# DLRM tower kernel: reordered start-up loads and dense transpose, split residual subtraction, and rescheduled gather pauses and tile-3 turns

A Trainium2 kernel in raw Bass, reviewed for correctness before it was run.

## The reference

~~~python
import numpy as np
import jax
import jax.numpy as jnp
def _softmax(x, axis=-1):
    return jax.nn.softmax(x, axis=axis)
def _gelu(x):
    return jax.nn.gelu(x, approximate=True)
def _silu(x):
    return jax.nn.silu(x)
def _sigmoid(x):
    return jax.nn.sigmoid(x)
def _layernorm(x, axis=-1, eps=1e-05):
    m = jnp.mean(x, axis=axis, keepdims=True)
    v = jnp.var(x, axis=axis, keepdims=True)
    return (x - m) / jnp.sqrt(v + eps)
def _scatter_add(tgt, idx, src, axis=0):
    return tgt.at[idx].add(src)
def _segment_sum(src, seg, n):
    return jax.ops.segment_sum(src, seg, n)
kernel_name = 'mk_dlrm_tower_d1_rec_r8_55998f'
def setup_inputs(seed: int=0):
    np.random.seed(seed)
    _w = jnp.asarray
    def _rec_inputs():
        import jax
        import jax.numpy as jnp
        _tk = jax.random.key(seed)
        ids = jnp.stack([jax.random.randint(jax.random.fold_in(_tk, 200 + f), (512,), 0, v, jnp.int32) for f, v in enumerate([125000, 1250, 1000, 12500, 1000, 12500, 1250, 1000, 1250, 1000, 1000, 12500, 1000, 1000, 12500, 1000, 1250, 12500, 1250, 12500, 1250, 1000, 1000, 1000, 1250, 1000])], axis=1)
        tbl_0 = 0.05 * jax.random.normal(jax.random.fold_in(_tk, 500 + 0), (125000, 128), jnp.float32)
        tbl_1 = 0.05 * jax.random.normal(jax.random.fold_in(_tk, 500 + 1), (1250, 128), jnp.float32)
        tbl_2 = 0.05 * jax.random.normal(jax.random.fold_in(_tk, 500 + 2), (1000, 128), jnp.float32)
        tbl_3 = 0.05 * jax.random.normal(jax.random.fold_in(_tk, 500 + 3), (12500, 128), jnp.float32)
        tbl_4 = 0.05 * jax.random.normal(jax.random.fold_in(_tk, 500 + 4), (1000, 128), jnp.float32)
        tbl_5 = 0.05 * jax.random.normal(jax.random.fold_in(_tk, 500 + 5), (12500, 128), jnp.float32)
        tbl_6 = 0.05 * jax.random.normal(jax.random.fold_in(_tk, 500 + 6), (1250, 128), jnp.float32)
        tbl_7 = 0.05 * jax.random.normal(jax.random.fold_in(_tk, 500 + 7), (1000, 128), jnp.float32)
        tbl_8 = 0.05 * jax.random.normal(jax.random.fold_in(_tk, 500 + 8), (1250, 128), jnp.float32)
        tbl_9 = 0.05 * jax.random.normal(jax.random.fold_in(_tk, 500 + 9), (1000, 128), jnp.float32)
        tbl_10 = 0.05 * jax.random.normal(jax.random.fold_in(_tk, 500 + 10), (1000, 128), jnp.float32)
        tbl_11 = 0.05 * jax.random.normal(jax.random.fold_in(_tk, 500 + 11), (12500, 128), jnp.float32)
        tbl_12 = 0.05 * jax.random.normal(jax.random.fold_in(_tk, 500 + 12), (1000, 128), jnp.float32)
        tbl_13 = 0.05 * jax.random.normal(jax.random.fold_in(_tk, 500 + 13), (1000, 128), jnp.float32)
        tbl_14 = 0.05 * jax.random.normal(jax.random.fold_in(_tk, 500 + 14), (12500, 128), jnp.float32)
        tbl_15 = 0.05 * jax.random.normal(jax.random.fold_in(_tk, 500 + 15), (1000, 128), jnp.float32)
        tbl_16 = 0.05 * jax.random.normal(jax.random.fold_in(_tk, 500 + 16), (1250, 128), jnp.float32)
        tbl_17 = 0.05 * jax.random.normal(jax.random.fold_in(_tk, 500 + 17), (12500, 128), jnp.float32)
        tbl_18 = 0.05 * jax.random.normal(jax.random.fold_in(_tk, 500 + 18), (1250, 128), jnp.float32)
        tbl_19 = 0.05 * jax.random.normal(jax.random.fold_in(_tk, 500 + 19), (12500, 128), jnp.float32)
        tbl_20 = 0.05 * jax.random.normal(jax.random.fold_in(_tk, 500 + 20), (1250, 128), jnp.float32)
        tbl_21 = 0.05 * jax.random.normal(jax.random.fold_in(_tk, 500 + 21), (1000, 128), jnp.float32)
        tbl_22 = 0.05 * jax.random.normal(jax.random.fold_in(_tk, 500 + 22), (1000, 128), jnp.float32)
        tbl_23 = 0.05 * jax.random.normal(jax.random.fold_in(_tk, 500 + 23), (1000, 128), jnp.float32)
        tbl_24 = 0.05 * jax.random.normal(jax.random.fold_in(_tk, 500 + 24), (1250, 128), jnp.float32)
        tbl_25 = 0.05 * jax.random.normal(jax.random.fold_in(_tk, 500 + 25), (1000, 128), jnp.float32)
        _rk = jax.random.fold_in(_tk, 7)
        r_dense_features = -0.000520686 + 1.00062 * jax.random.normal(jax.random.fold_in(_rk, 101), (512, 128), jnp.float32)
        W_top1 = 0.0405887 * jax.random.normal(jax.random.fold_in(_tk, 801), (607, 512), jnp.float32)
        W_top2 = 0.0441942 * jax.random.normal(jax.random.fold_in(_tk, 802), (512, 256), jnp.float32)
        W_top3 = 0.0625 * jax.random.normal(jax.random.fold_in(_tk, 803), (256, 1), jnp.float32)
        b_top1 = jnp.zeros((512,), jnp.float32)
        b_top2 = jnp.zeros((256,), jnp.float32)
        return (r_dense_features, ids, tbl_0, tbl_1, tbl_2, tbl_3, tbl_4, tbl_5, tbl_6, tbl_7, tbl_8, tbl_9, tbl_10, tbl_11, tbl_12, tbl_13, tbl_14, tbl_15, tbl_16, tbl_17, tbl_18, tbl_19, tbl_20, tbl_21, tbl_22, tbl_23, tbl_24, tbl_25, W_top1, b_top1, W_top2, b_top2, W_top3)
    r_dense_features, ids, tbl_0, tbl_1, tbl_2, tbl_3, tbl_4, tbl_5, tbl_6, tbl_7, tbl_8, tbl_9, tbl_10, tbl_11, tbl_12, tbl_13, tbl_14, tbl_15, tbl_16, tbl_17, tbl_18, tbl_19, tbl_20, tbl_21, tbl_22, tbl_23, tbl_24, tbl_25, W_top1, b_top1, W_top2, b_top2, W_top3 = _rec_inputs()
    def _L0_rec_setup():
        import jax, jax.numpy as jnp
        import numpy as np
        F = 26
        N = F + 1
        _TRIU_I, _TRIU_J = np.triu_indices(N, k=1)
        key = jax.random.key(seed)
        k1, k2 = jax.random.split(key)
        B, D = (2048, 128)
        dense_features = jax.random.normal(k1, (B, D), dtype=jnp.float32)
        sparse_features = jax.random.normal(k2, (B, F, D), dtype=jnp.float32)
        return {'dense_features': dense_features, 'sparse_features': sparse_features}
    _L0_rec_all = _L0_rec_setup()
    _L0_rec_in = {k: v for k, v in _L0_rec_all.items() if k in ()}
    del _L0_rec_all
    return {'r_dense_features': r_dense_features, 'ids': ids, 'tbl_0': tbl_0, 'tbl_1': tbl_1, 'tbl_2': tbl_2, 'tbl_3': tbl_3, 'tbl_4': tbl_4, 'tbl_5': tbl_5, 'tbl_6': tbl_6, 'tbl_7': tbl_7, 'tbl_8': tbl_8, 'tbl_9': tbl_9, 'tbl_10': tbl_10, 'tbl_11': tbl_11, 'tbl_12': tbl_12, 'tbl_13': tbl_13, 'tbl_14': tbl_14, 'tbl_15': tbl_15, 'tbl_16': tbl_16, 'tbl_17': tbl_17, 'tbl_18': tbl_18, 'tbl_19': tbl_19, 'tbl_20': tbl_20, 'tbl_21': tbl_21, 'tbl_22': tbl_22, 'tbl_23': tbl_23, 'tbl_24': tbl_24, 'tbl_25': tbl_25, 'W_top1': W_top1, 'b_top1': b_top1, 'W_top2': W_top2, 'b_top2': b_top2, 'W_top3': W_top3}
def reference(r_dense_features, ids, tbl_0, tbl_1, tbl_2, tbl_3, tbl_4, tbl_5, tbl_6, tbl_7, tbl_8, tbl_9, tbl_10, tbl_11, tbl_12, tbl_13, tbl_14, tbl_15, tbl_16, tbl_17, tbl_18, tbl_19, tbl_20, tbl_21, tbl_22, tbl_23, tbl_24, tbl_25, W_top1, b_top1, W_top2, b_top2, W_top3):
    import jax
    import jax.numpy as jnp
    def _L0_rec_ref(dense_features, sparse_features):
        import jax, jax.numpy as jnp
        import numpy as np
        F = 26
        N = F + 1
        _TRIU_I, _TRIU_J = np.triu_indices(N, k=1)
        combined = jnp.concatenate([dense_features[:, None, :], sparse_features], axis=1)
        interactions = jnp.einsum('bnd,bmd->bnm', combined, combined)
        interactions_flat = interactions[:, _TRIU_I, _TRIU_J]
        return jnp.concatenate([dense_features, interactions_flat], axis=1)
    e = jnp.stack([tbl_0[ids[:, 0]], tbl_1[ids[:, 1]], tbl_2[ids[:, 2]], tbl_3[ids[:, 3]], tbl_4[ids[:, 4]], tbl_5[ids[:, 5]], tbl_6[ids[:, 6]], tbl_7[ids[:, 7]], tbl_8[ids[:, 8]], tbl_9[ids[:, 9]], tbl_10[ids[:, 10]], tbl_11[ids[:, 11]], tbl_12[ids[:, 12]], tbl_13[ids[:, 13]], tbl_14[ids[:, 14]], tbl_15[ids[:, 15]], tbl_16[ids[:, 16]], tbl_17[ids[:, 17]], tbl_18[ids[:, 18]], tbl_19[ids[:, 19]], tbl_20[ids[:, 20]], tbl_21[ids[:, 21]], tbl_22[ids[:, 22]], tbl_23[ids[:, 23]], tbl_24[ids[:, 24]], tbl_25[ids[:, 25]]], axis=1)
    z = _L0_rec_ref(r_dense_features, e)
    z = z.reshape(z.shape[0], -1)
    h = jnp.concatenate([z, r_dense_features], axis=1)
    h = jnp.maximum(h @ W_top1 + b_top1, 0.0)
    h = jnp.maximum(h @ W_top2 + b_top2, 0.0)
    y = h @ W_top3
    return y
_drawn_inputs = setup_inputs
def setup_inputs(seed=0):
    import zlib
    import numpy as np
    out = dict(_drawn_inputs(seed))
    spreads = {'b_top1': (0.0, 0.1), 'b_top2': (0.0, 0.1)}
    factors = {}
    for name, (base, spread) in spreads.items():
        noise = np.random.default_rng([zlib.crc32(name.encode()), seed]).standard_normal(out[name].shape)
        drawn = base * np.exp(spread * noise) if base else spread * noise
        out[name] = jnp.asarray(drawn.astype(out[name].dtype))
    for name, factor in factors.items():
        out[name] = (out[name] * factor).astype(out[name].dtype)
    return out
~~~

## The kernel before

This version passed the check below.

~~~python
from contextlib import ExitStack
import concourse.bass as bass
import numpy as np
from concourse import mybir
F32 = mybir.dt.float32
F32R = mybir.dt.float32r
I32 = mybir.dt.int32
U32 = mybir.dt.uint32
ALU = mybir.AluOpType
ACT = mybir.ActivationFunctionType
P = 128
BATCH = 512
TILES = BATCH // P
DIM = 128
NUM_TABLES = 26
NODES = NUM_TABLES + 1
SLOTS = 32
QUAD = 32
TABLE_ROWS = [125000, 1250, 1000, 12500, 1000, 12500, 1250, 1000, 1250, 1000, 1000, 12500, 1000,
              1000, 12500, 1000, 1250, 12500, 1250, 12500, 1250, 1000, 1000, 1000, 1250, 1000]
FULL_CHUNKS = 8
ACT_CHUNK = FULL_CHUNKS - 1
LONG_CHUNKS = 2
NUM_PICKED = 14
PAIRS = NUM_PICKED // 2
SHORT_ROWS = P * FULL_CHUNKS
BY_ROWS = sorted((f for f, rows in enumerate(TABLE_ROWS) if rows <= P * (FULL_CHUNKS + LONG_CHUNKS)),
                 key=lambda f: TABLE_ROWS[f])[:NUM_PICKED]
LONG = [f for f in BY_ROWS if TABLE_ROWS[f] > SHORT_ROWS]
PICKED = LONG + [f for f in BY_ROWS if f not in LONG]
PASSES = []
for pair in range(PAIRS):
    if 2 * pair < len(LONG):
        PASSES.append((pair, SHORT_ROWS, LONG_CHUNKS, True, False))
        PASSES.append((pair, 0, FULL_CHUNKS, False, True))
    else:
        PASSES.append((pair, 0, FULL_CHUNKS, True, True))
NP = len(PASSES)
CHUNKS_OF = [n for _, _, n, _, _ in PASSES]
DVE_CHUNKS = [min(n, ACT_CHUNK) for n in CHUNKS_OF]
ACT_CHUNKS = [n - d for n, d in zip(CHUNKS_OF, DVE_CHUNKS)]
CHUNKS_BEFORE = [sum(CHUNKS_OF[:p]) for p in range(NP + 1)]
DVE_BEFORE = [sum(DVE_CHUNKS[:p]) for p in range(NP + 1)]
ACT_BEFORE = [sum(ACT_CHUNKS[:p]) for p in range(NP + 1)]
LAST_PASS = [max(p for p in range(NP) if PASSES[p][0] == pair) for pair in range(PAIRS)]
FIRST_PASS = [min(p for p in range(NP) if PASSES[p][0] == pair) for pair in range(PAIRS)]
GATHERED = [f for f in range(NUM_TABLES) if f not in PICKED]
NODE_AT = [0] + [1 + f for f in PICKED + GATHERED]
FIRST_GATHERED = 1 + NUM_PICKED
IDS_RING = 2
PASS_RING = 3
TABLE_RING = 2 * PASS_RING
GROUPS = [range(s, min(s + 4, len(GATHERED))) for s in range(0, len(GATHERED), 4)]
NG = len(GROUPS)
GATHER_RING = 3
PICK_TURNS = {NP - 3: [(0, 0)], NP - 2: [(0, 1)], NP - 1: [(0, 2), (1, 0)]}
PAUSES = {(3, 2): 1}
LANDED_FIRST = [(3, 0), (3, 1)]
LO_AFTER = [[0], [1, 2]] + [[p + 1] for p in range(2, NP - 1)] + [[]]
def raw_slot(p):
    return 2 * ((p - NP) % PASS_RING)
def last_use(p, c):
    for q in range(p - 1, -1, -1):
        if c < CHUNKS_OF[q]:
            return CHUNKS_BEFORE[q] + c + 1
    return None
IN_COLUMNS = np.arange(P).reshape(2, 2, QUAD).transpose(0, 2, 1).reshape(P)
REPEATS = [0, 1, 9]
SLOT_NODE = list(range(NODES)) + REPEATS
LAYERS = [[(30, 23), (30, 19), (30, 5), (28, 1)],
          [(8, 2), (10, 7), (15, 11), (19, 15)]]
CHUNKS = 4
BIAS_QUAD, BIAS_ROW = 3, P - 1
H1, H2 = 512, 256
K1, K2 = H1 // P, H2 // P
H1_ACT = 3
PARTS = [(0, QUAD // 2), (QUAD // 2, QUAD)]
def pair_rows():
    held = {}
    for quads in LAYERS:
        for q, (rows, c0) in enumerate(quads):
            for k in range(CHUNKS):
                for r in range(rows):
                    held[QUAD * q + r, k] = (SLOT_NODE[r], c0 + k)
    at = {}
    for place, (i, c) in held.items():
        if i != c:
            at[min(i, c), max(i, c)] = place
    assert len(at) == NODES * (NODES - 1) // 2
    out = []
    for (i, c), (part, chunk) in at.items():
        a, b = sorted((NODE_AT[i], NODE_AT[c]))
        out.append((part, chunk, DIM + a * NODES - a * (a + 1) // 2 + (b - a - 1)))
    return out
def mover(t, g):
    return ["scalar", "scalar", "vector"][g] if t == 0 else ["scalar", "vector"][g % 2]
def moved_count(engine, tile, group):
    return sum(mover(t, g) == engine for t in range(tile + 1) for g in range(NG)
               if (t, g) <= (tile, group))
def pieces_of(t):
    return PARTS if t == 0 else [(0, QUAD)]
def pieces_before(t):
    return sum(len(pieces_of(u)) for u in range(t))
def build(nc, dense, ids, ids_picked, picked_tables, tables, w1, w2, w3, b2, out):
    with ExitStack() as ctx:
        def sb(name, shape, dt=F32):
            return ctx.enter_context(nc.sbuf_tensor(name, shape, dt))
        def psum(name, shape):
            return ctx.enter_context(nc.psum_tensor(name, shape, F32))
        def sem(name):
            return ctx.enter_context(nc.semaphore(name))
        ids_sb = sb("ids_sb", [P, TILES, NUM_TABLES], I32)
        ids_row = sb("ids_row", [P, IDS_RING, 2, BATCH], I32)
        dense_sb = sb("dense_sb", [P, TILES, DIM])
        w2_sb = sb("w2_sb", [P, K1, H2])
        w3_sb = sb("w3_sb", [P, K2])
        b2_sb = sb("b2_sb", [P, K2])
        identity = sb("identity", [P, P])
        row_number = {0: sb("row_number", [P, FULL_CHUNKS]), SHORT_ROWS: sb("row_number_long", [P, LONG_CHUNKS])}
        minus_row = sb("minus_row", [P, FULL_CHUNKS])
        distance = sb("distance", [P, 2, BATCH])
        table_raw = sb("table_raw", [P, TABLE_RING, FULL_CHUNKS, DIM])
        table_hi = sb("table_hi", [P, 2, 2, FULL_CHUNKS, DIM], F32R)
        table_lo = sb("table_lo", [P, 2, 2, FULL_CHUNKS, DIM], F32R)
        onehot = sb("onehot", [P, FULL_CHUNKS, 2, BATCH], F32R)
        w1_slots = table_raw[:, 0:3].rearrange("p s c d -> p (s c d)")
        w1_sb = w1_slots.rearrange("p (c o) -> p c o", o=H1)
        rows = sb("rows", [P, GATHER_RING, len(GATHERED), DIM])
        dense_t = sb("dense_t", [DIM, BATCH])
        cols = sb("cols", [DIM, BATCH, SLOTS])
        z = sb("z", [P, 2, CHUNKS, P])
        h1 = sb("h1", [P, 2, K1, P])
        h2 = sb("h2", [P, 2, K2, P])
        y_sb = sb("y_sb", [1, BATCH])
        dots_ps = psum("dots_ps", [P, QUAD, 2, SLOTS])
        acc_ps = [psum("acc_ps0", [P, 512]), psum("acc_ps1", [P, 512])]
        turn_ps = [psum("turn_ps0", [P, 4, P]), psum("turn_ps1", [P, 4, P])]
        spare = [dots_ps[:, 8 * i:8 * (i + 1)].rearrange("p b e c -> p (b e c)") for i in range(2)]
        def picked_ps(pair):
            return [acc_ps[0][:], acc_ps[1][:]] if (PAIRS - 1 - pair) % 2 == 0 else spare
        def h1_ps(o):
            return acc_ps[0][:, o * P:(o + 1) * P] if o < H1_ACT else acc_ps[1][:, 0:P]
        def h2_ps(t, o):
            if t >= TILES - 2:
                return turn_ps[o][:, 0, :]
            return acc_ps[0][:, 3 * P:4 * P] if o == 0 else acc_ps[1][:, P:2 * P]
        def y_ps(t):
            return turn_ps[1][0:1, 1, :] if t >= TILES - 2 else acc_ps[1][0:1, 2 * P:3 * P]
        ids_in = sem("ids_in")
        ids_row_in = [sem(f"ids_row_in{i}") for i in range(IDS_RING)]
        dense_in = sem("dense_in")
        w1_in = sem("w1_in")
        w2_in = sem("w2_in")
        small_in = sem("small_in")
        table_in = [sem(f"table_in{i}") for i in range(TABLE_RING)]
        rows_in = [[sem(f"rows_in{t}_{g}") for g in range(NG)] for t in range(TILES)]
        ones_ready = sem("ones_ready")
        identity_ready = sem("identity_ready")
        numbers_ready = sem("numbers_ready")
        cleared = sem("cleared")
        hi_ready = sem("hi_ready")
        lo_ready = sem("lo_ready")
        onehot_ready = {"scalar": sem("onehot_ready_act"), "vector": sem("onehot_ready_dve")}
        distance_ready = sem("distance_ready")
        hi_used = sem("hi_used")
        chunk_done = sem("chunk_done")
        last_done = sem("last_done")
        picked_moved = sem("picked_moved")
        first_moved = sem("first_moved")
        rest_moved = sem("rest_moved")
        dense_turned = sem("dense_turned")
        dense_moved = sem("dense_moved")
        turned = sem("turned")
        turned_moved = {"scalar": sem("turned_moved_act"), "vector": sem("turned_moved_dve")}
        dots_done = sem("dots_done")
        under_moved = {"scalar": sem("under_moved_act"), "vector": sem("under_moved_dve")}
        z_ready = {"scalar": sem("z_ready_act"), "vector": sem("z_ready_dve")}
        w1_folded = sem("w1_folded")
        layer1_done = sem("layer1_done")
        h1_ready = {"scalar": sem("h1_ready_act"), "vector": sem("h1_ready_dve")}
        layer2_done = sem("layer2_done")
        h2_ready = {"scalar": sem("h2_ready_act"), "vector": sem("h2_ready_dve")}
        layer3_done = sem("layer3_done")
        y_moved = sem("y_moved")
        out_done = sem("out_done")
        block = ctx.enter_context(nc.Block())
        @block.sync
        def _(sp):
            def load_ids_row(pair):
                src = ids_picked[pair:pair + 1].to_broadcast([P, 2, BATCH])
                sp.dma_start(ids_row[:, pair % IDS_RING], src).then_inc(ids_row_in[pair % IDS_RING], 16)
            def load_tables(p):
                n = CHUNKS_OF[p]
                for i in range(2):
                    slot = raw_slot(p) + i
                    r0 = 2 * P * CHUNKS_BEFORE[p] + i * P * n
                    src = picked_tables[r0:r0 + P * n].rearrange("(p c) d -> p c d", c=n)
                    sp.dma_start(table_raw[:, slot, 0:n], src).then_inc(table_in[slot], 16)
            for p in range(PASS_RING):
                if PASSES[p][3] and PASSES[p][0] < IDS_RING:
                    load_ids_row(PASSES[p][0])
                load_tables(p)
            sp.dma_start(w2_sb[:], w2.rearrange("(k p) o -> p k o", p=P)).then_inc(w2_in, 16)
            sp.dma_start(w3_sb[:], w3).then_inc(small_in, 16)
            sp.dma_start(b2_sb[:], b2).then_inc(small_in, 16)
            for pair in range(IDS_RING, PAIRS):
                p = FIRST_PASS[pair]
                if p >= PASS_RING:
                    sp.wait_ge(lo_ready, p - PASS_RING + 1)
                    load_tables(p)
                last = LAST_PASS[pair - IDS_RING]
                sp.wait_ge(onehot_ready["vector"], DVE_BEFORE[last + 1])
                sp.wait_ge(onehot_ready["scalar"], ACT_BEFORE[last + 1])
                load_ids_row(pair)
            sp.wait_ge(lo_ready, NP - 1)
            sp.dma_start(w1_sb, w1).then_inc(w1_in, 16)
            sp.wait_ge(y_moved, TILES)
            sp.dma_start(out.rearrange("(o b) c -> o (b c)", o=1), y_sb[:]).then_inc(out_done, 16)
            sp.wait_ge(out_done, 16)
        @block.gpsimd
        def _(pool):
            nc.gpsimd.iota(row_number[0][:], pattern=[[1, FULL_CHUNKS]], base=0, channel_multiplier=FULL_CHUNKS,
                           allow_small_or_imprecise_dtypes=True).then_inc(numbers_ready, 1)
            nc.gpsimd.iota(row_number[SHORT_ROWS][:], pattern=[[1, LONG_CHUNKS]], base=SHORT_ROWS,
                           channel_multiplier=LONG_CHUNKS,
                           allow_small_or_imprecise_dtypes=True).then_inc(numbers_ready, 1)
            nc.gpsimd.iota(minus_row[:], pattern=[[-1, FULL_CHUNKS]], base=0, channel_multiplier=-FULL_CHUNKS,
                           allow_small_or_imprecise_dtypes=True).then_inc(numbers_ready, 1)
            nc.gpsimd.memset(identity[:], 1.0).then_inc(ones_ready, 1)
            pool.wait_ge(ones_ready, 1)
            nc.gpsimd.affine_select(out=identity[:], in_=identity[:], compare_op=ALU.is_equal, fill=0.0,
                                    base=0, pattern=[[-1, P]],
                                    channel_multiplier=1).then_inc(identity_ready, 1)
            pool.wait_ge(ids_in, 16)
            for t in range(TILES):
                for g, group in enumerate(GROUPS):
                    if t >= GATHER_RING:
                        pool.wait_ge(turned, (t - GATHER_RING) * NG + g + 1)
                    if (t, g) in PAUSES:
                        pool.wait_ge(dots_done, 2 * (PAUSES[t, g] + 1))
                    for n in group:
                        f = GATHERED[n]
                        index = bass.IndirectOffsetOnAxis(ap=ids_sb[:, t, f:f + 1].bitcast(U32), axis=0)
                        nc.gpsimd.indirect_dma_start(rows[:, t % GATHER_RING, n, :], None, tables[f][:, :],
                                                     index).then_inc(rows_in[t][g], 16)
        def move_turned(engine, wait_ge, copy, t, g):
            if t >= TILES or mover(t, g) != engine:
                return
            wait_ge(turned, t * NG + g + 1)
            n0, n1 = FIRST_GATHERED + GROUPS[g][0], FIRST_GATHERED + GROUPS[g][-1] + 1
            bank = turn_ps[(1 + t * NG + g) % 2]
            copy(cols[:, t * P:(t + 1) * P, n0:n1].rearrange("d b n -> d n b"),
                 bank[:, 0:n1 - n0, :]).then_inc(turned_moved[engine], 1)
        def move_columns(copy, t, s, samples, layer):
            b0, b1 = samples
            for q, (rows_of, c0) in enumerate(LAYERS[layer]):
                src = dots_ps[QUAD * s:QUAD * s + rows_of, b0:b1, s % 2, c0 - 1:c0 - 1 + CHUNKS]
                last = copy(z[QUAD * q:QUAD * q + rows_of, t % 2, :, QUAD * s + b0:QUAD * s + b1],
                            src.rearrange("i b c -> i c b"))
            return last
        def move_under(engine, wait_ge, copy, t, i, s):
            wait_ge(dots_done, 2 * t + (i + 1 if len(pieces_of(t)) == 2 else 2))
            if t >= 2:
                wait_ge(layer1_done, 2 * (t - 1))
            if t == 0:
                wait_ge(cleared, 2)
            move_columns(copy, t, s, pieces_of(t)[i], 0).then_inc(under_moved[engine], 1)
        def move_over(engine, wait_ge, copy, t, i, s):
            wait_ge(under_moved[engine], 2 * (pieces_before(t) + i) + s // 2 + 1)
            move_columns(copy, t, s, pieces_of(t)[i], 1).then_inc(z_ready[engine], 1)
        @block.scalar
        def _(act):
            act.dma_start(ids_sb[:], ids).then_inc(ids_in, 16)
            act.dma_start(dense_sb[:], dense.rearrange("(t p) d -> p t d", p=P)).then_inc(dense_in, 16)
            def copy(dst, src):
                return nc.scalar.activation(dst, src, ACT.Copy)
            def split_hi(p):
                n = CHUNKS_OF[p]
                if p >= 2:
                    act.wait_ge(hi_used, p - 1)
                    act.wait_ge(lo_ready, p - 1)
                for i in range(2):
                    slot = raw_slot(p) + i
                    act.wait_ge(table_in[slot], 16 * (p // PASS_RING + 1))
                    copy(table_hi[:, p % 2, i, 0:n], table_raw[:, slot, 0:n]).then_inc(hi_ready, 1)
            def measure(p):
                pair = PASSES[p][0]
                act.wait_ge(ids_row_in[pair % IDS_RING], 16 * (pair // IDS_RING + 1))
                if ACT_BEFORE[p] == 0:
                    act.wait_ge(numbers_ready, 3)
                else:
                    act.wait_ge(onehot_ready["scalar"], ACT_BEFORE[p])
                nc.scalar.activation(distance[:], ids_row[:, pair % IDS_RING], ACT.Abs,
                                     bias=minus_row[:, ACT_CHUNK:ACT_CHUNK + 1]).then_inc(distance_ready, 1)
            def finish_onehot(p):
                used = last_use(p, ACT_CHUNK)
                if used:
                    act.wait_ge(chunk_done, used)
                act.wait_ge(distance_ready, ACT_BEFORE[p + 1])
                nc.scalar.activation(onehot[:, ACT_CHUNK], distance[:], ACT.Relu, bias=1.0,
                                     scale=-1.0).then_inc(onehot_ready["scalar"], 1)
            def move_picked(pair):
                act.wait_ge(chunk_done, CHUNKS_BEFORE[LAST_PASS[pair] + 1])
                for i in range(2):
                    place = 1 + 2 * pair + i
                    src = picked_ps(pair)[i]
                    if place in REPEATS:
                        copy(cols[:, :, NODES + REPEATS.index(place)], src)
                    copy(cols[:, :, place], src).then_inc(picked_moved, 1)
            def move_group(t, g):
                move_turned("scalar", act.wait_ge, copy, t, g)
            act.wait_ge(dense_turned, 1)
            dense_turned_ps = turn_ps[0][:].rearrange("d t b -> d (t b)")
            copy(dense_t[:].rearrange("d (h e j) -> d h e j", e=2, j=QUAD),
                 dense_turned_ps.rearrange("d (h j e) -> d h e j", e=2, j=QUAD))
            copy(cols[:, :, 0], dense_turned_ps)
            copy(cols[:, :, NODES + REPEATS.index(0)], dense_turned_ps).then_inc(dense_moved, 1)
            split_hi(0)
            for p in range(NP):
                if ACT_CHUNKS[p]:
                    measure(p)
                if p + 1 < NP:
                    split_hi(p + 1)
                if ACT_CHUNKS[p]:
                    finish_onehot(p)
                if p >= 1:
                    for t, g in PICK_TURNS.get(p - 1, ()):
                        move_group(t, g)
                    if PASSES[p - 1][4]:
                        move_picked(PASSES[p - 1][0])
            for t, g in PICK_TURNS.get(NP - 1, ()):
                move_group(t, g)
            act.wait_ge(last_done, 1)
            copy(cols[:, 0:P, NUM_PICKED - 1], picked_ps(PAIRS - 1)[0][:, 0:P]).then_inc(first_moved, 1)
            copy(cols[:, P:BATCH, NUM_PICKED - 1], picked_ps(PAIRS - 1)[0][:, P:BATCH]).then_inc(rest_moved, 1)
            for g in range(NG):
                if (1, g) not in PICK_TURNS[NP - 1]:
                    move_group(1, g)
            act.wait_ge(small_in, 32)
            def evacuate(t, i, s):
                move_under("scalar", act.wait_ge, copy, t, i, s)
                move_over("scalar", act.wait_ge, copy, t, i, s)
            def activate1(t):
                act.wait_ge(layer1_done, 2 * t + 1)
                if t >= 2:
                    act.wait_ge(layer2_done, 2 * (t - 1))
                nc.scalar.activation(h1[:, t % 2, 0:H1_ACT, :].rearrange("p k b -> p (k b)"),
                                     acc_ps[0][:, 0:H1_ACT * P], ACT.Relu).then_inc(h1_ready["scalar"], 1)
            def activate2(t):
                act.wait_ge(layer2_done, 2 * t + 1)
                if t >= 2:
                    act.wait_ge(layer3_done, t - 1)
                nc.scalar.activation(h2[:, t % 2, 0, :], h2_ps(t, 0), ACT.Relu,
                                     bias=b2_sb[:, 0:1]).then_inc(h2_ready["scalar"], 1)
            for i in range(2):
                evacuate(0, i, 0)
                evacuate(0, i, 2)
            for t in range(TILES):
                move_group(t + 2, 0)
                if t + 1 < TILES:
                    evacuate(t + 1, 0, 0)
                activate1(t)
                for g in range(2, NG):
                    move_group(t + 2, g)
                if t + 1 < TILES:
                    evacuate(t + 1, 0, 2)
                activate2(t)
        @block.vector
        def _(dve):
            copy = nc.vector.tensor_copy
            nc.vector.memset(z[0:QUAD * BIAS_QUAD], 0.0)
            nc.vector.memset(z[QUAD * BIAS_QUAD:P], 1.0).then_inc(cleared, 1)
            nc.vector.memset(cols[:, :, len(SLOT_NODE):SLOTS], 0.0).then_inc(cleared, 1)
            def make_onehot(p):
                pair, first_row = PASSES[p][0:2]
                dve.wait_ge(ids_row_in[pair % IDS_RING], 16 * (pair // IDS_RING + 1))
                for c in range(DVE_CHUNKS[p]):
                    used = last_use(p, c)
                    if used:
                        dve.wait_ge(chunk_done, used)
                    nc.vector.tensor_scalar(onehot[:, c], ids_row[:, pair % IDS_RING],
                                            row_number[first_row][:, c:c + 1], None,
                                            ALU.is_equal).then_inc(onehot_ready["vector"], 1)
            def split_lo(p):
                n = CHUNKS_OF[p]
                slot = raw_slot(p)
                dve.wait_ge(hi_ready, 2 * p + 2)
                if p >= 2:
                    dve.wait_ge(chunk_done, CHUNKS_BEFORE[p - 1])
                nc.vector.tensor_tensor(table_lo[:, p % 2, :, 0:n], table_raw[:, slot:slot + 2, 0:n],
                                        table_hi[:, p % 2, :, 0:n], ALU.subtract).then_inc(lo_ready, 1)
            def move_group(t, g):
                move_turned("vector", dve.wait_ge, copy, t, g)
            dve.wait_ge(numbers_ready, 3)
            for p in range(NP):
                make_onehot(p)
                for q in LO_AFTER[p]:
                    split_lo(q)
                for t, g in PICK_TURNS.get(p, ()):
                    move_group(t, g)
            dve.wait_ge(w1_in, 16)
            nc.vector.tensor_tensor(w1_sb[:, CHUNKS], w1_sb[:, CHUNKS], w1_sb[:, CHUNKS + 1],
                                    ALU.add).then_inc(w1_folded, 1)
            dve.wait_ge(last_done, 2)
            copy(cols[:, 0:P, NUM_PICKED], picked_ps(PAIRS - 1)[1][:, 0:P]).then_inc(first_moved, 1)
            for g in range(NG):
                if (1, g) not in PICK_TURNS[NP - 1]:
                    move_group(1, g)
            copy(cols[:, P:BATCH, NUM_PICKED], picked_ps(PAIRS - 1)[1][:, P:BATCH]).then_inc(rest_moved, 1)
            dve.wait_ge(small_in, 32)
            def under(t, i, s):
                move_under("vector", dve.wait_ge, copy, t, i, s)
            def over(t, i, s):
                move_over("vector", dve.wait_ge, copy, t, i, s)
            def activate1(t):
                dve.wait_ge(layer1_done, 2 * t + 2)
                if t >= 2:
                    dve.wait_ge(layer2_done, 2 * (t - 1))
                nc.vector.tensor_scalar(h1[:, t % 2, H1_ACT, :], h1_ps(H1_ACT), 0.0, None,
                                        ALU.max).then_inc(h1_ready["vector"], 1)
            def activate2(t):
                dve.wait_ge(layer2_done, 2 * t + 2)
                if t >= 2:
                    dve.wait_ge(layer3_done, t - 1)
                nc.vector.tensor_scalar(h2[:, t % 2, 1, :], h2_ps(t, 1), b2_sb[:, 1:2], 0.0,
                                        ALU.add, ALU.max).then_inc(h2_ready["vector"], 1)
            def move_y(t):
                dve.wait_ge(layer3_done, t + 1)
                copy(y_sb[:, t * P:(t + 1) * P], y_ps(t)).then_inc(y_moved, 1)
            for i in range(2):
                for s in (1, 3):
                    under(0, i, s)
                    over(0, i, s)
            for t in range(TILES):
                if t >= 1:
                    move_y(t - 1)
                move_group(t + 2, 1)
                if t + 1 < TILES:
                    under(t + 1, 0, 1)
                    over(t + 1, 0, 1)
                for g in range(2, NG):
                    move_group(t + 2, g)
                if t + 1 < TILES:
                    under(t + 1, 0, 3)
                activate1(t)
                if t + 1 < TILES:
                    over(t + 1, 0, 3)
                activate2(t)
            move_y(TILES - 1)
        @block.tensor
        def _(pe):
            def pick(p):
                pair, _, n, first, last_one = PASSES[p]
                sums = picked_ps(pair)
                pe.wait_ge(hi_ready, 2 * p + 2)
                if first and pair >= 2:
                    pe.wait_ge(picked_moved, 2 * (pair - 1))
                for c in range(n):
                    if c == ACT_CHUNK:
                        pe.wait_ge(onehot_ready["scalar"], ACT_BEFORE[p + 1])
                    else:
                        pe.wait_ge(onehot_ready["vector"], DVE_BEFORE[p] + c + 1)
                    for i in range(2):
                        last = nc.tensor.matmul(sums[i], table_hi[:, p % 2, i, c, :], onehot[:, c, i, :],
                                                start=first and c == 0, stop=False)
                last.then_inc(hi_used, 1)
                for t, g in PICK_TURNS.get(p, ()):
                    turn(t, g)
                pe.wait_ge(lo_ready, p + 1)
                def low(i, c):
                    return nc.tensor.matmul(sums[i], table_lo[:, p % 2, i, c, :],
                                            onehot[:, c, i, :], start=False, stop=last_one and c == n - 1)
                if p < NP - 1:
                    for c in range(n):
                        low(0, c)
                        low(1, c).then_inc(chunk_done, 1)
                else:
                    for i in range(2):
                        for c in range(n):
                            last = low(i, c)
                        last.then_inc(last_done, 1)
            def turn(t, g):
                if t >= TILES:
                    return
                m = t * NG + g
                pe.wait_ge(rows_in[t][g], 16 * len(GROUPS[g]))
                if m == 1:
                    pe.wait_ge(dense_moved, 1)
                if m >= 2:
                    before = ((m - 2) // NG, (m - 2) % NG)
                    engine = mover(*before)
                    pe.wait_ge(turned_moved[engine], moved_count(engine, *before))
                for i, n in enumerate(GROUPS[g]):
                    last = nc.tensor.transpose(turn_ps[(1 + m) % 2][:, i, :], rows[:, t % GATHER_RING, n, :],
                                               identity[:])
                last.then_inc(turned, 1)
            def dots(t, between=None):
                if t == 0:
                    pe.wait_ge(dense_moved, 1)
                    pe.wait_ge(picked_moved, NUM_PICKED - 2)
                    pe.wait_ge(first_moved, 2)
                    pe.wait_ge(cleared, 2)
                    for u, g in LANDED_FIRST:
                        pe.wait_ge(rows_in[u][g], 16 * len(GROUPS[g]))
                if t == 1:
                    pe.wait_ge(rest_moved, 2)
                for engine in ("scalar", "vector"):
                    pe.wait_ge(turned_moved[engine], moved_count(engine, t, NG - 1))
                for i, (b0, b1) in enumerate(PARTS):
                    for engine in ("scalar", "vector"):
                        if t == 1:
                            pe.wait_ge(z_ready[engine], 2 * (i + 1))
                        if t >= 2:
                            pe.wait_ge(z_ready[engine], 2 * pieces_before(t))
                    for b in range(b0, b1):
                        for g in range(2):
                            first = t * P + 2 * QUAD * g + 2 * b
                            two = cols[:, first:first + 2, :]
                            last = nc.tensor.matmul(dots_ps[2 * QUAD * g:2 * QUAD * (g + 1), b, :, 0:NODES - 1],
                                                    two.rearrange("d b n -> d (b n)"), two[:, :, 1:NODES],
                                                    start=True, stop=True)
                    last.then_inc(dots_done, 1)
                    if i == 0 and between:
                        between()
            def layer1_dense(t):
                if t == 0:
                    pe.wait_ge(w1_folded, 1)
                    pe.wait_ge(rest_moved, 2)
                for o in range(K1):
                    if t >= 1 and o == 0:
                        pe.wait_ge(h1_ready["scalar"], t)
                        pe.wait_ge(h2_ready["scalar"], min(t, TILES - 2))
                    if t >= 1 and o == H1_ACT:
                        pe.wait_ge(h1_ready["vector"], t)
                        pe.wait_ge(y_moved, min(t, TILES - 2))
                    nc.tensor.matmul(h1_ps(o), w1_sb[:, CHUNKS, o * P:(o + 1) * P],
                                     dense_t[:, t * P:(t + 1) * P], start=o in (0, H1_ACT), stop=False,
                                     skip_group_check=True)
            def layer1(t, blocks):
                pe.wait_ge(z_ready["scalar"], 2 * pieces_before(t + 1))
                pe.wait_ge(z_ready["vector"], 2 * pieces_before(t + 1))
                for o in blocks:
                    for c in range(CHUNKS):
                        last = nc.tensor.matmul(h1_ps(o), w1_sb[:, c, o * P:(o + 1) * P], z[:, t % 2, c, :],
                                                start=False, stop=(c == CHUNKS - 1), skip_group_check=True)
                last.then_inc(layer1_done, 1)
            def layer2(t):
                if t == 0:
                    pe.wait_ge(w2_in, 16)
                if t >= 1:
                    pe.wait_ge(y_moved, t)
                pe.wait_ge(h1_ready["scalar"], t + 1)
                for o in range(K2):
                    for k in range(K1):
                        if o == 0 and k == H1_ACT:
                            pe.wait_ge(h1_ready["vector"], t + 1)
                        last = nc.tensor.matmul(h2_ps(t, o), w2_sb[:, k, o * P:(o + 1) * P],
                                                h1[:, t % 2, k, :], start=(k == 0), stop=(k == K1 - 1))
                    last.then_inc(layer2_done, 1)
            def layer3(t):
                if t == 0:
                    pe.wait_ge(small_in, 32)
                pe.wait_ge(h2_ready["scalar"], t + 1)
                pe.wait_ge(h2_ready["vector"], t + 1)
                for k in range(K2):
                    last = nc.tensor.matmul(y_ps(t), w3_sb[:, k:k + 1], h2[:, t % 2, k, :],
                                            start=(k == 0), stop=(k == K2 - 1))
                last.then_inc(layer3_done, 1)
            pe.wait_ge(identity_ready, 1)
            pe.wait_ge(dense_in, 16)
            for t in range(TILES):
                last = nc.tensor.transpose(turn_ps[0][:, t, :], dense_sb[:, t, :], identity[:])
            last.then_inc(dense_turned, 1)
            for p in range(NP):
                pick(p)
            for g in range(NG):
                if (1, g) not in PICK_TURNS[NP - 1]:
                    turn(1, g)
            dots(0)
            layer1_dense(0)
            dots(1)
            turn(2, 0)
            turn(2, 1)
            layer1(0, range(H1_ACT))
            for g in range(2, NG):
                turn(2, g)
            layer1(0, (H1_ACT,))
            layer2(0)
            for t in range(1, TILES):
                if t + 1 < TILES:
                    dots(t + 1, between=lambda: layer3(t - 1))
                    turn(t + 2, 0)
                    turn(t + 2, 1)
                layer1_dense(t)
                if t + 1 == TILES:
                    layer3(t - 1)
                layer1(t, range(H1_ACT))
                for g in range(2, NG):
                    turn(t + 2, g)
                layer1(t, (H1_ACT,))
                layer2(t)
            layer3(TILES - 1)
def kernel(**inputs):
    import concourse.bacc as bacc
    from concourse.bass_utils import run_bass_kernel_spmd
    nc = bacc.Bacc("TRN2", target_bir_lowering=False, num_devices=1)
    arrays = {}
    def declare(name, a):
        a = np.ascontiguousarray(a)
        arrays[name] = a
        return nc.dram_tensor(name, a.shape, mybir.dt.from_np(a.dtype), kind="ExternalInput").ap()
    w = np.asarray(inputs["W_top1"])
    w1 = np.zeros((P, CHUNKS + 2, H1), w.dtype)
    part, chunk, row = np.array(pair_rows()).T
    w1[part, chunk] = w[row]
    w1[BIAS_ROW, 0] = inputs["b_top1"]
    w1[:, CHUNKS] = w[:DIM]
    w1[:, CHUNKS + 1] = w[-DIM:]
    order = (np.arange(TILES)[:, None] * P + IN_COLUMNS).reshape(BATCH)
    ids = np.asarray(inputs["ids"])[order]
    padded = np.zeros((2 * P * CHUNKS_BEFORE[NP], DIM), w.dtype)
    for p, (pair, first_row, n, _, _) in enumerate(PASSES):
        for i in range(2):
            part = np.asarray(inputs[f"tbl_{PICKED[2 * pair + i]}"])[first_row:first_row + P * n]
            r0 = 2 * P * CHUNKS_BEFORE[p] + i * P * n
            padded[r0:r0 + len(part)] = part
    out = nc.dram_tensor("out_y", (BATCH, 1), F32, kind="ExternalOutput").ap()
    build(nc,
          declare("dense", np.asarray(inputs["r_dense_features"])[order]),
          declare("ids", ids.reshape(TILES, P, NUM_TABLES).transpose(1, 0, 2)),
          declare("ids_picked", ids[:, PICKED].T.reshape(PAIRS, 2, BATCH)),
          declare("picked_tables", padded),
          {f: declare(f"tbl_{f}", inputs[f"tbl_{f}"]) for f in GATHERED},
          declare("w1", w1),
          declare("w2", inputs["W_top2"]),
          declare("w3", np.asarray(inputs["W_top3"]).reshape(K2, P).T),
          declare("b2", np.asarray(inputs["b_top2"]).reshape(K2, P).T),
          out)
    result = run_bass_kernel_spmd(nc, [arrays], core_ids=[0])
    return result.results[0]["out_y"]
~~~

## The change

The change shortens the start of the kernel and smooths the tail. The dense features are loaded later and transposed in the middle of pass 2, with their three evacuation copies spread over ScalarE iterations 3 to 5, so that the first table pass starts at once. The residual subtraction on VectorE is cut into four-chunk pieces. The last gathers are paused at finer points, the last turn moves behind layer 2, and host-side layouts make the dense, w2 and small-weight loads plain contiguous DMAs.

~~~diff
--- before.py
+++ after.py
@@ -43,8 +43,9 @@
 DVE_BEFORE = [sum(DVE_CHUNKS[:p]) for p in range(NP + 1)]
 ACT_BEFORE = [sum(ACT_CHUNKS[:p]) for p in range(NP + 1)]
 LAST_PASS = [max(p for p in range(NP) if PASSES[p][0] == pair) for pair in range(PAIRS)]
 FIRST_PASS = [min(p for p in range(NP) if PASSES[p][0] == pair) for pair in range(PAIRS)]
+LO_PIECE = 4
 GATHERED = [f for f in range(NUM_TABLES) if f not in PICKED]
 NODE_AT = [0] + [1 + f for f in PICKED + GATHERED]
 FIRST_GATHERED = 1 + NUM_PICKED
 IDS_RING = 2
@@ -53,10 +54,11 @@
 GROUPS = [range(s, min(s + 4, len(GATHERED))) for s in range(0, len(GATHERED), 4)]
 NG = len(GROUPS)
 GATHER_RING = 3
 PICK_TURNS = {NP - 3: [(0, 0)], NP - 2: [(0, 1)], NP - 1: [(0, 2), (1, 0)]}
-PAUSES = {(3, 2): 1}
-LANDED_FIRST = [(3, 0), (3, 1)]
+DENSE_PASS = 2
+PAUSES = {(3, 1): 1, (3, 2): 2}
+LANDED = {0: [(2, 2), (3, 0)], 2: [(3, 1)]}
 LO_AFTER = [[0], [1, 2]] + [[p + 1] for p in range(2, NP - 1)] + [[]]
 def raw_slot(p):
     return 2 * ((p - NP) % PASS_RING)
 def last_use(p, c):
@@ -100,9 +102,9 @@
 def pieces_of(t):
     return PARTS if t == 0 else [(0, QUAD)]
 def pieces_before(t):
     return sum(len(pieces_of(u)) for u in range(t))
-def build(nc, dense, ids, ids_picked, picked_tables, tables, w1, w2, w3, b2, out):
+def build(nc, dense, ids, ids_picked, picked_tables, tables, w1, w2, last_weights, out):
     with ExitStack() as ctx:
         def sb(name, shape, dt=F32):
             return ctx.enter_context(nc.sbuf_tensor(name, shape, dt))
         def psum(name, shape):
@@ -112,10 +114,10 @@
         ids_sb = sb("ids_sb", [P, TILES, NUM_TABLES], I32)
         ids_row = sb("ids_row", [P, IDS_RING, 2, BATCH], I32)
         dense_sb = sb("dense_sb", [P, TILES, DIM])
         w2_sb = sb("w2_sb", [P, K1, H2])
-        w3_sb = sb("w3_sb", [P, K2])
-        b2_sb = sb("b2_sb", [P, K2])
+        last_sb = sb("last_sb", [P, 2, K2])
+        w3_sb, b2_sb = last_sb[:, 0], last_sb[:, 1]
         identity = sb("identity", [P, P])
         row_number = {0: sb("row_number", [P, FULL_CHUNKS]), SHORT_ROWS: sb("row_number_long", [P, LONG_CHUNKS])}
         minus_row = sb("minus_row", [P, FULL_CHUNKS])
         distance = sb("distance", [P, 2, BATCH])
@@ -195,15 +197,16 @@
                     slot = raw_slot(p) + i
                     r0 = 2 * P * CHUNKS_BEFORE[p] + i * P * n
                     src = picked_tables[r0:r0 + P * n].rearrange("(p c) d -> p c d", c=n)
                     sp.dma_start(table_raw[:, slot, 0:n], src).then_inc(table_in[slot], 16)
-            for p in range(PASS_RING):
-                if PASSES[p][3] and PASSES[p][0] < IDS_RING:
-                    load_ids_row(PASSES[p][0])
-                load_tables(p)
-            sp.dma_start(w2_sb[:], w2.rearrange("(k p) o -> p k o", p=P)).then_inc(w2_in, 16)
-            sp.dma_start(w3_sb[:], w3).then_inc(small_in, 16)
-            sp.dma_start(b2_sb[:], b2).then_inc(small_in, 16)
+            load_ids_row(0)
+            load_tables(0)
+            load_tables(1)
+            load_ids_row(1)
+            load_tables(2)
+            sp.dma_start(dense_sb[:], dense).then_inc(dense_in, 16)
+            sp.dma_start(w2_sb[:], w2).then_inc(w2_in, 16)
+            sp.dma_start(last_sb[:], last_weights).then_inc(small_in, 16)
             for pair in range(IDS_RING, PAIRS):
                 p = FIRST_PASS[pair]
                 if p >= PASS_RING:
                     sp.wait_ge(lo_ready, p - PASS_RING + 1)
@@ -270,9 +273,8 @@
             move_columns(copy, t, s, pieces_of(t)[i], 1).then_inc(z_ready[engine], 1)
         @block.scalar
         def _(act):
             act.dma_start(ids_sb[:], ids).then_inc(ids_in, 16)
-            act.dma_start(dense_sb[:], dense.rearrange("(t p) d -> p t d", p=P)).then_inc(dense_in, 16)
             def copy(dst, src):
                 return nc.scalar.activation(dst, src, ACT.Copy)
             def split_hi(p):
                 n = CHUNKS_OF[p]
@@ -308,36 +310,43 @@
                         copy(cols[:, :, NODES + REPEATS.index(place)], src)
                     copy(cols[:, :, place], src).then_inc(picked_moved, 1)
             def move_group(t, g):
                 move_turned("scalar", act.wait_ge, copy, t, g)
-            act.wait_ge(dense_turned, 1)
-            dense_turned_ps = turn_ps[0][:].rearrange("d t b -> d (t b)")
-            copy(dense_t[:].rearrange("d (h e j) -> d h e j", e=2, j=QUAD),
-                 dense_turned_ps.rearrange("d (h j e) -> d h e j", e=2, j=QUAD))
-            copy(cols[:, :, 0], dense_turned_ps)
-            copy(cols[:, :, NODES + REPEATS.index(0)], dense_turned_ps).then_inc(dense_moved, 1)
+            def move_dense(part):
+                turned_ps = turn_ps[0][:].rearrange("d t b -> d (t b)")
+                if part == 0:
+                    act.wait_ge(dense_turned, 1)
+                    copy(dense_t[:].rearrange("d (h e j) -> d h e j", e=2, j=QUAD),
+                         turned_ps.rearrange("d (h j e) -> d h e j", e=2, j=QUAD)).then_inc(dense_moved, 1)
+                else:
+                    slot = 0 if part == 1 else NODES + REPEATS.index(0)
+                    copy(cols[:, :, slot], turned_ps).then_inc(dense_moved, 1)
             split_hi(0)
-            for p in range(NP):
-                if ACT_CHUNKS[p]:
+            measure(1)
+            finish_onehot(1)
+            split_hi(1)
+            for p in range(1, NP):
+                if p >= 2:
                     measure(p)
                 if p + 1 < NP:
                     split_hi(p + 1)
-                if ACT_CHUNKS[p]:
+                if p >= 2:
                     finish_onehot(p)
-                if p >= 1:
-                    for t, g in PICK_TURNS.get(p - 1, ()):
-                        move_group(t, g)
-                    if PASSES[p - 1][4]:
-                        move_picked(PASSES[p - 1][0])
+                for t, g in PICK_TURNS.get(p - 1, ()):
+                    move_group(t, g)
+                if PASSES[p - 1][4]:
+                    move_picked(PASSES[p - 1][0])
+                if p - DENSE_PASS in (1, 2, 3):
+                    move_dense(p - DENSE_PASS - 1)
             for t, g in PICK_TURNS.get(NP - 1, ()):
                 move_group(t, g)
             act.wait_ge(last_done, 1)
             copy(cols[:, 0:P, NUM_PICKED - 1], picked_ps(PAIRS - 1)[0][:, 0:P]).then_inc(first_moved, 1)
             copy(cols[:, P:BATCH, NUM_PICKED - 1], picked_ps(PAIRS - 1)[0][:, P:BATCH]).then_inc(rest_moved, 1)
             for g in range(NG):
                 if (1, g) not in PICK_TURNS[NP - 1]:
                     move_group(1, g)
-            act.wait_ge(small_in, 32)
+            act.wait_ge(small_in, 16)
             def evacuate(t, i, s):
                 move_under("scalar", act.wait_ge, copy, t, i, s)
                 move_over("scalar", act.wait_ge, copy, t, i, s)
             def activate1(t):
@@ -359,13 +368,17 @@
                 move_group(t + 2, 0)
                 if t + 1 < TILES:
                     evacuate(t + 1, 0, 0)
                 activate1(t)
-                for g in range(2, NG):
-                    move_group(t + 2, g)
+                if t == 0:
+                    for g in range(2, NG):
+                        move_group(t + 2, g)
                 if t + 1 < TILES:
                     evacuate(t + 1, 0, 2)
                 activate2(t)
+                if t >= 1:
+                    for g in range(2, NG):
+                        move_group(t + 2, g)
         @block.vector
         def _(dve):
             copy = nc.vector.tensor_copy
             nc.vector.memset(z[0:QUAD * BIAS_QUAD], 0.0)
@@ -386,10 +399,14 @@
                 slot = raw_slot(p)
                 dve.wait_ge(hi_ready, 2 * p + 2)
                 if p >= 2:
                     dve.wait_ge(chunk_done, CHUNKS_BEFORE[p - 1])
-                nc.vector.tensor_tensor(table_lo[:, p % 2, :, 0:n], table_raw[:, slot:slot + 2, 0:n],
-                                        table_hi[:, p % 2, :, 0:n], ALU.subtract).then_inc(lo_ready, 1)
+                for i in range(2):
+                    for c0 in range(0, n, LO_PIECE):
+                        part = slice(c0, min(c0 + LO_PIECE, n))
+                        last = nc.vector.tensor_tensor(table_lo[:, p % 2, i, part], table_raw[:, slot + i, part],
+                                                       table_hi[:, p % 2, i, part], ALU.subtract)
+                last.then_inc(lo_ready, 1)
             def move_group(t, g):
                 move_turned("vector", dve.wait_ge, copy, t, g)
             dve.wait_ge(numbers_ready, 3)
             for p in range(NP):
@@ -406,9 +423,9 @@
             for g in range(NG):
                 if (1, g) not in PICK_TURNS[NP - 1]:
                     move_group(1, g)
             copy(cols[:, P:BATCH, NUM_PICKED], picked_ps(PAIRS - 1)[1][:, P:BATCH]).then_inc(rest_moved, 1)
-            dve.wait_ge(small_in, 32)
+            dve.wait_ge(small_in, 16)
             def under(t, i, s):
                 move_under("vector", dve.wait_ge, copy, t, i, s)
             def over(t, i, s):
                 move_over("vector", dve.wait_ge, copy, t, i, s)
@@ -437,10 +454,8 @@
                 move_group(t + 2, 1)
                 if t + 1 < TILES:
                     under(t + 1, 0, 1)
                     over(t + 1, 0, 1)
-                for g in range(2, NG):
-                    move_group(t + 2, g)
                 if t + 1 < TILES:
                     under(t + 1, 0, 3)
                 activate1(t)
                 if t + 1 < TILES:
@@ -463,8 +478,10 @@
                     for i in range(2):
                         last = nc.tensor.matmul(sums[i], table_hi[:, p % 2, i, c, :], onehot[:, c, i, :],
                                                 start=first and c == 0, stop=False)
                 last.then_inc(hi_used, 1)
+                if p == DENSE_PASS:
+                    turn_dense()
                 for t, g in PICK_TURNS.get(p, ()):
                     turn(t, g)
                 pe.wait_ge(lo_ready, p + 1)
                 def low(i, c):
@@ -478,15 +495,20 @@
                     for i in range(2):
                         for c in range(n):
                             last = low(i, c)
                         last.then_inc(last_done, 1)
+            def turn_dense():
+                pe.wait_ge(dense_in, 16)
+                for t in range(TILES):
+                    last = nc.tensor.transpose(turn_ps[0][:, t, :], dense_sb[:, t, :], identity[:])
+                last.then_inc(dense_turned, 1)
             def turn(t, g):
                 if t >= TILES:
                     return
                 m = t * NG + g
                 pe.wait_ge(rows_in[t][g], 16 * len(GROUPS[g]))
                 if m == 1:
-                    pe.wait_ge(dense_moved, 1)
+                    pe.wait_ge(dense_moved, 3)
                 if m >= 2:
                     before = ((m - 2) // NG, (m - 2) % NG)
                     engine = mover(*before)
                     pe.wait_ge(turned_moved[engine], moved_count(engine, *before))
@@ -495,14 +517,14 @@
                                                identity[:])
                 last.then_inc(turned, 1)
             def dots(t, between=None):
                 if t == 0:
-                    pe.wait_ge(dense_moved, 1)
+                    pe.wait_ge(dense_moved, 3)
                     pe.wait_ge(picked_moved, NUM_PICKED - 2)
                     pe.wait_ge(first_moved, 2)
                     pe.wait_ge(cleared, 2)
-                    for u, g in LANDED_FIRST:
-                        pe.wait_ge(rows_in[u][g], 16 * len(GROUPS[g]))
+                for u, g in LANDED.get(t, ()):
+                    pe.wait_ge(rows_in[u][g], 16 * len(GROUPS[g]))
                 if t == 1:
                     pe.wait_ge(rest_moved, 2)
                 for engine in ("scalar", "vector"):
                     pe.wait_ge(turned_moved[engine], moved_count(engine, t, NG - 1))
@@ -558,20 +580,16 @@
                                                 h1[:, t % 2, k, :], start=(k == 0), stop=(k == K1 - 1))
                     last.then_inc(layer2_done, 1)
             def layer3(t):
                 if t == 0:
-                    pe.wait_ge(small_in, 32)
+                    pe.wait_ge(small_in, 16)
                 pe.wait_ge(h2_ready["scalar"], t + 1)
                 pe.wait_ge(h2_ready["vector"], t + 1)
                 for k in range(K2):
                     last = nc.tensor.matmul(y_ps(t), w3_sb[:, k:k + 1], h2[:, t % 2, k, :],
                                             start=(k == 0), stop=(k == K2 - 1))
                 last.then_inc(layer3_done, 1)
             pe.wait_ge(identity_ready, 1)
-            pe.wait_ge(dense_in, 16)
-            for t in range(TILES):
-                last = nc.tensor.transpose(turn_ps[0][:, t, :], dense_sb[:, t, :], identity[:])
-            last.then_inc(dense_turned, 1)
             for p in range(NP):
                 pick(p)
             for g in range(NG):
                 if (1, g) not in PICK_TURNS[NP - 1]:
@@ -594,12 +612,12 @@
                 layer1_dense(t)
                 if t + 1 == TILES:
                     layer3(t - 1)
                 layer1(t, range(H1_ACT))
+                layer1(t, (H1_ACT,))
+                layer2(t)
                 for g in range(2, NG):
                     turn(t + 2, g)
-                layer1(t, (H1_ACT,))
-                layer2(t)
             layer3(TILES - 1)
 def kernel(**inputs):
     import concourse.bacc as bacc
     from concourse.bass_utils import run_bass_kernel_spmd
@@ -625,16 +643,16 @@
             r0 = 2 * P * CHUNKS_BEFORE[p] + i * P * n
             padded[r0:r0 + len(part)] = part
     out = nc.dram_tensor("out_y", (BATCH, 1), F32, kind="ExternalOutput").ap()
     build(nc,
-          declare("dense", np.asarray(inputs["r_dense_features"])[order]),
+          declare("dense", np.asarray(inputs["r_dense_features"])[order].reshape(TILES, P, DIM).transpose(1, 0, 2)),
           declare("ids", ids.reshape(TILES, P, NUM_TABLES).transpose(1, 0, 2)),
           declare("ids_picked", ids[:, PICKED].T.reshape(PAIRS, 2, BATCH)),
           declare("picked_tables", padded),
           {f: declare(f"tbl_{f}", inputs[f"tbl_{f}"]) for f in GATHERED},
           declare("w1", w1),
-          declare("w2", inputs["W_top2"]),
-          declare("w3", np.asarray(inputs["W_top3"]).reshape(K2, P).T),
-          declare("b2", np.asarray(inputs["b_top2"]).reshape(K2, P).T),
+          declare("w2", np.asarray(inputs["W_top2"]).reshape(K1, P, H2).transpose(1, 0, 2)),
+          declare("last_weights", np.stack([np.asarray(inputs["W_top3"]).reshape(K2, P).T,
+                                            np.asarray(inputs["b_top2"]).reshape(K2, P).T], axis=1)),
           out)
     result = run_bass_kernel_spmd(nc, [arrays], core_ids=[0])
     return result.results[0]["out_y"]
~~~

## The check

The check is the build for the chip, then a run in the instruction-level simulator with its race detector on. The run must end, and the outputs must be finite and agree with the reference within bounds. The ways it can end:

A. it passes
B. a data race: two accesses to the same memory (SBUF, PSUM or DRAM) that nothing orders, a PSUM bank conflict among them
C. a semaphore race: a wait that different increments can meet, or an increment or clear that is not ordered with a wait and can change what the wait sees
D. deadlock or hang: instructions wait on each other for ever, whether the build finds the cycle, the simulator stops, or the run times out
E. NaN or inf turns up in an output or on the way
F. wrong values: finite, but they differ from the reference by more than the check allows
G. a read of memory that was never written or still holds another tile's data, or an access out of bounds
H. the build refuses the kernel: no space, an operand or instruction that the hardware rules do not allow, or a check of the builder such as low-precision accumulation
I. the chip stops the program with an error

## The review, before the run

Constants: there are 7 pairs, `NP` = 8, `CHUNKS_OF` = [2,8,8,8,8,8,8,8], `ACT_BEFORE` = [0,0,1,…,7], `NG` = 3, and `DENSE_PASS` = 2 falls in pair 1.

**turn_ps[0] and dense.** `turn_dense()` writes bank `turn_ps[0]` during pass 2, after `dense_in` ≥ 16. The open accumulation of pair 1 lies in `spare`, in other banks. ScalarE reads `turn_ps[0]` in iterations 3, 4 and 5; part 0 waits `dense_turned`, and parts 1 and 2 follow on the same engine. The next PE writer of that bank is `turn(0, 1)` (m = 1, pass 6), behind `pe.wait_ge(dense_moved, 3)`, which exactly matches the three increments. `turn(0, 0)` in pass 5 uses bank 1. ScalarE reaches part 2 after needing only `chunk_done` ≥ 34 (pass 4 complete), so there is no cycle with pass 6. `dots(0)` also waits for 3, which covers `dense_t` and cols slots 0 and 27.

**ScalarE start.** `measure(1)` waits `ids_row_in[0]` and `numbers_ready` 3. `finish_onehot(1)` has no earlier use of chunk 7 (pass 0 has two chunks) and waits `distance_ready` ≥ 1. `split_hi(0)` and `split_hi(1)` still raise `hi_ready` to 2 and then 4. `measure(2)` waits for scalar onehot ≥ 1, so `distance` is free. `split_hi(2)` needs `hi_used` ≥ 1 and `lo_ready` ≥ 1, both from pass 0. No cycle.

**split_lo pieces.** There are four instructions for n = 8 and two for n = 2, and together they cover every chunk. One increment on the last gives one `lo_ready` per pass. Earlier pieces finish before it on the same engine, the same pattern as `move_columns` in the version that passed. Reuse of `table_raw`, `table_hi` and `table_lo` therefore stays ordered by `lo_ready`, `hi_used` and `chunk_done`. Values are unchanged, since the subtraction is elementwise.

**SP loads.** The unrolled order equals the old loop's order. `small_in` now gets one DMA of 16, and all three waiters were lowered to 16. The `w1` load still waits `lo_ready` ≥ 7, which frees raw slots 0 to 3.

**Pauses and landed waits.** `dots(0)` waits for gathers (2,2) and (3,0), which the pool issues before any pause; (3,0) needs only `turned` ≥ 1, from pass 5. Gather (3,1) waits `dots_done` ≥ 4, that is tiles 0 and 1, and `dots(2)` waits for it afterwards. Gather (3,2) waits `dots_done` ≥ 6, and `turn(3, 2)` runs after `dots(2)`. All waits point backwards.

**Moved turn.** This deserves the least trust, because two engines changed order together. On PE at t = 1: `layer1`, `layer2(1)`, then `turn(3, 2)`. On ScalarE: `activate2(1)`, which needs `layer2_done` ≥ 3, then `move_group(3, 2)`. The orders agree. `turn(3, 2)` is m = 11 in bank 0 and waits for the scalar move of (3,0), done at the start of ScalarE's t = 1. `dots(3)` waits for all tile-3 moves, so `layer2(2)` may then reuse `turn_ps` for `h2_ps`. Turns remain in m order, so `turned` counts hold. The loop deleted on VectorE only covered g = 2, which `mover` gives to scalar, so it did nothing. At t = 0 the order is as before on both engines.

**PSUM conflicts.** The Trainium skill, "PSUM — Partial Sum Buffer", forbids two engines in one bank and quadrant at once. `layer2` still waits `h1_ready` before writing the acc banks, and `layer1_dense` still waits `y_moved`. No new overlap arises.

**Layouts.** Dense becomes [P, TILES, DIM] and w2 becomes [P, K1, H2], the same mapping as the old rearranges. `last_weights` is [P, 2, K2], with plane 0 = w3 and plane 1 = b2, matching `last_sb[:, 0], last_sb[:, 1]`. `declare` makes each contiguous. No removed name is still used. SBUF use is practically the same.

Chances: A 93%, B 2%, C 1%, D 2%, E 0.3%, F 0.7%, G 0.3%, H 0.6%, I 0.1%.

Forecast: A

## The result

The version passed the check. It also gave the right result on a Trainium2 chip.

## Which parts matter

Each of these was run through the same check:

- the change without its part at lines 339 to 391 (from `act.wait_ge(small_in, 32)`) of the kernel before: deadlocked ("DeadlockException: Deadlock detected! / simulate(): machine quiescent with 17 timeline(s) still parked — deadlock: /   core 0 I-1233: parked on SemWait { wait: SyncWait { sync_type: semaphore, id: 148, ant_name: Some("z_ready_act"), wait_mode: sem_ge_imm, wait_value: Some(2), wait_reg: None }, receive_overhead_ns: 12 }")

## Why

**The small-weight count.** Two loads of 16 each became one: `sp.dma_start(last_sb[:], last_weights).then_inc(small_in, 16)`. All three waits fell to 16: ScalarE before its evacuations, VectorE at the same stage, and PE in `layer3(0)`.

The run with a part left out bears directly on this. Lines 339 to 391 of the older kernel hold three edits: ScalarE's `small_in` threshold, ScalarE's place for the last turned group, and the split subtraction. Restoring them puts back `act.wait_ge(small_in, 32)`, while the single load still gives 16.

On ScalarE that wait comes before `evacuate(0, 0, 0)` and `evacuate(0, 0, 2)`, which make the first two increments of `z_ready["scalar"]`. On PE, `dots(0)` and `layer1_dense(0)` come first, then `dots(1)` waits. So PE waits for ScalarE, and ScalarE waits for 16 counts that no instruction issues.

The printed wait is on `z_ready_act` with value 2. Only `pe.wait_ge(z_ready[engine], 2 * (i + 1))` with t = 1 and i = 0 asks for 2. `layer1(0)` would ask for 4 and `dots(2)` for 6.

That run does not separate the three edits. By reading, the old ScalarE order alone should not block. `layer2(1)` on PE needs `h1_ready["scalar"]` ≥ 2, which `activate1(1)` gives before ScalarE would wait for `turn(3, 2)`. The old single subtraction also gave one `lo_ready` per pass. Neither was restored alone (not run).

**The dense transpose.** `turn_dense()` fills `turn_ps[0]` in pass 2. ScalarE reads it three times, in iterations 3, 4 and 5, each adding one to `dense_moved`. The next writer of that bank is `turn(0, 1)`, m = 1, behind `pe.wait_ge(dense_moved, 3)`. With the old threshold of 1, the order would rest on another wait: before `turn(0, 1)`, pass 6 on PE waits for `onehot_ready["scalar"]` ≥ 6, which ScalarE raises in iteration 6, after the third copy in its own order (not run).

**Pauses against landed waits.** `dots(0)` waits for gathers (2, 2) and (3, 0). The pool issues both before its first pause, and (3, 0) needs only `turned` ≥ 1. Gather (3, 1) waits for `dots_done` ≥ 4, the increments of `dots(0)` and `dots(1)`; `dots(2)` then waits for it. Gather (3, 2) waits for 6, which `dots(2)` completes, and `turn(3, 2)` comes after.

The old `LANDED_FIRST = [(3, 0), (3, 1)]` with the new `PAUSES` would close a cycle. `dots(0)` on PE would wait for (3, 1) before making any increment, and the pool would hold (3, 1) until 4 (not run).

**The split subtraction.** The four pieces of a full pass cover both tables and all eight chunks, and only the last carries `lo_ready`. VectorE runs its queue in order, so that one increment stands for all four. An increment on each piece would have raised `lo_ready` too early, letting `load_tables` overwrite raw data still being read (not run).

**The moved turn.** PE does `layer2(1)` and then `turn(3, 2)`; ScalarE does `activate2(1)` and then `move_group(3, 2)`. Before `layer2(2)` reuses `turn_ps`, `dots(3)` has waited for every tile-3 move.

**Not settled.** No run removes the dense move, the pauses or the PE reorder singly, so their safety rests on the passing check and the reading above.

## On a chip

The result states that this version was also right on a Trainium2 chip, so the usual gap is closed for the run reported. Whether every timing on a chip stays free of a PSUM collision, which the Trainium skill's "PSUM — Partial Sum Buffer" says the hardware does not arbitrate, rests on the semaphores in the code and not on that one run.

## The review in hindsight

The forecast was right. It was reached by matching each changed count with its waits: "`small_in` now gets one DMA of 16, and all three waiters were lowered to 16", and three `dense_moved` increments against the wait for 3. The first is the match that the restored part broke, and that run deadlocked at a wait downstream of it.

The gather reasoning was also sound. It followed the pool's program order and the `dots_done` values 4 and 6, and found every wait pointing backwards.

One weighting is open to remark. The review gave the least trust to the moved turn "because two engines changed order together". Yet pairing the new PE order with the old ScalarE order appears only to delay ScalarE, since `activate1(1)` precedes the wait for the turn in both. The tighter couplings were the `small_in` total and the pair `PAUSES` and `LANDED`, where a stale wait or a stale `LANDED` list would stop the kernel. The review counted both correctly but did not rank them as the most fragile.

On the split subtraction it gave two grounds: earlier pieces finish first on the same engine, and `move_columns` already relied on that. The first is the one that carries the argument.

## What to carry to other kernels

When several loads are merged into one, recount the semaphore's total and recheck every wait on it, on every engine, against the new total. One wait left above what the increments can reach stops its engine for ever, and the simulator may print a different semaphore, further down the chain. Trace such a message back: find which wait asks for the printed value, which engine should raise it, and where that engine stands.
